# A change to a kernel

A Trainium2 kernel in raw Bass. Each change is traced through the code before it is run; then its result is given, and at the end why.

## The inputs

The reference program's inputs, by name, type and shape:

~~~text
L0_attn_hidden_states: float32 [8, 2048, 256]
L0_attn_W_in: float32 [256, 1288]
L0_attn_conv_w: float32 [768, 4]
L0_attn_conv_b: float32 [768]
L0_attn_dt_bias: float32 [8]
L0_attn_A_log: float32 [8]
L0_attn_D: float32 [8]
L0_attn_norm_w: float32 [512]
L0_attn_W_out: float32 [512, 256]
L0_ffn_gate_w: float32 [256, 8]
L0_ffn_gate_b: float32 [8]
L0_ffn_expert_w: float32 [8, 256, 256]
L0_ffn_expert_b: float32 [8, 256]
L0_c: float32 [8, 256]
L0_wmod: float32 [256, 1536]
~~~

## The kernel

This version passes the check below. Parts that the changes do not touch are left out, as marked.

~~~python
from contextlib import ExitStack
import numpy as np
import concourse.bass as bass
from concourse import mybir
ALU = mybir.AluOpType
ACT = mybir.ActivationFunctionType
AX = mybir.AxisListType
F32 = mybir.dt.float32
F32R = mybir.dt.float32r
BF16 = mybir.dt.bfloat16
P = 128
def adaln_mamba_moe(nc, x_in, w_in, conv_w, conv_b, dt_bias, a_log, d_skip, norm_w, w_out,
                    gate_w, gate_b, exp_w, exp_b, c_in, w_mod, out):
    NB, L, DM = x_in.shape
    DI = w_out.shape[0]
    NH = a_log.shape[0]
    HD = DI // NH
# ... lines 18 to 21 left out
    KT = DM // P
    FT = CD // P
    XT = DI // P
    T = 4
    GT = T * P
    HT = GT // 2
# ... lines 28 to 30 left out
    HALO = 4
# ... lines 32 to 37 left out
    NH2 = 3
    assert NS == P and DI == 512 and DM == 256 and FT == 6 and TAPS == 4 and 3 * NE <= 32
    CX = DI
    WC = CX + CD
    EC = NE * DM
# ... lines 43 to 45 left out
    with ExitStack() as ctx:
        def sb(name, shape, dt=F32):
            return ctx.enter_context(nc.sbuf_tensor(name, shape, dt))
        def bank(name, n=1):
# ... lines 50 to 55 left out
        py = bank("py")
        pe_ = bank("pe", 2)
# ... lines 58 to 66 left out
        e_hi = sb("e_hi", [P, KT, EC], F32R)
        e_lo = sb("e_lo", [P, KT, EC], F32R)
        wo_hi = sb("wo_hi", [P, XT, DM], F32R)
        wo_lo = sb("wo_lo", [P, XT, DM], F32R)
        eb3 = sb("eb3", [P, T, DM], F32R)
# ... lines 72 to 81 left out
        gates = sb("gates", [P, 2, 2, DM])
        rows = sb("rows", [32 + T * NH, 2 * DM])
        xin = sb("xin", [P, T, DM])
# ... lines 85 to 120 left out
        x2 = sb("x2", [P, NX2, DM])
        xres = sb("xres", [P, 2, DM])
# ... lines 123 to 126 left out
        xn2 = sb("xn2", [P, 2, DM])
        h2f = sb("h2f", [P, KT, 2 * P])
        h2_hi = sb("h2_hi", [P, NH2, KT, 2 * P], F32R)
        h2_lo = sb("h2_lo", [P, NH2, KT, 2 * P], F32R)
# ... lines 131 to 142 left out
        eacc = sb("eacc", [P, T, DM])
        ex = sb("ex", [P, 2, NP, DM])
# ... lines 145 to 161 left out
        S = {name: sem(name) for name in (
            "hT", "dtm", "dt2", "ft", "z", "cs", "G", "xT", "yoff", "ydiag", "state", "wout", "ssr", "ss", "h2T", "lgm", "lg2", "wgT", "bias", "expD", "expA", "gt",
# ... lines 164 to 181 left out
        grow, cs_rows = rows[0:NB], slice(32, 32 + T * NH)
        csR = rows[cs_rows, 0:2 * P].rearrange("p (a n) -> p a n", a=2)
        lm_flat = lm[:, 0].rearrange("p h n -> p (h n)")
        gsgn, gabs = (lm_flat[0:NB, i * 2 * DM:(i + 1) * 2 * DM] for i in range(2))
        stage_w = feat[:, 1].rearrange("p f n -> p (f n)")[:, 0:KT * WC].rearrange("p (k n) -> p k n", k=KT)
        gz_flat = gz[:].rearrange("p a f n -> p (a f n)")
        stage_m = [gz_flat[:, 6 * DM * k:6 * DM * (k + 1)] for k in range(KT)]
# ... lines 189 to 197 left out
        class Tile:
            def __init__(self, n):
# ... lines 200 to 203 left out
                self.tok = slice(self.t * P, (self.t + 1) * P)
                self.half = slice(self.j * P, (self.j + 1) * P)
# ... lines 206 to 208 left out
        def proj_bank(x, i):
            return pe_ if x.g == 0 and i % 2 else pa
# ... lines 211 to 220 left out
        for k in range(KT):
            loads[s_c].append((stage_m[k][:, 0:2 * DM], w_mod[k * P:(k + 1) * P, 0:2 * DM]))
            loads[s_mod].append((stage_m[k][:, 2 * DM:6 * DM], w_mod[k * P:(k + 1) * P, 2 * DM:6 * DM]))
# ... lines 224 to 237 left out
        for half in range(2):
            late.append((d_fm[half * HD:(half + 1) * HD], d_halves[:, :, half].to_broadcast([HD, XT])))
# ... lines 240 to 243 left out
        def _(sp):
# ... lines 245 to 272 left out
            def load_E(sp, x):
# ... lines 274 to 277 left out
                for half in range(2):
                    sp.dma_start(ebc[half * HD:(half + 1) * HD].rearrange("p (f n) -> p f n", n=P),
                                 rows[:, :, half].to_broadcast([HD, XT, P])).then_inc(s_E, 16)
# ... lines 281 to 309 left out
        def _(pool):
# ... lines 311 to 332 left out
                pool.tensor_tensor(ve1[:], mv1[:, :, 1], eps[:], ALU.add).then_inc(S["n_ve"], 1)
            def n_rstd(pool, x):
                pool.wait_ge(S["n_ve"], x.g + 1)
                if x.g >= 1:
                    pool.wait_ge(S["n_xn"], x.n)
                pool.tensor_tensor(rstd1[:], ve1[:], neghalf[:], ALU.pow).then_inc(S["n_rstd"], 1)
            def n_lo(pool, x):
                pool.wait_ge(S["n_hi"], x.pair + 1)
                if x.g >= 1:
                    pool.wait_ge(S["halo"], 2 * x.g)
                if x.g >= 2:
                    pool.wait_ge(S["z"], 2 * (x.g - 1))
                cols = slice(HALO + x.t * P, HALO + (x.t + 2) * P)
                pool.tensor_tensor(h_lo[:, x.q, :, cols], hf[:], h_hi[:, x.q, :, cols].bitcast(F32), ALU.subtract).then_inc(S["n_lo"], 1)
            def halo(pool, x):
                if x.g >= 2:
                    pool.wait_ge(S["ft"], FT * (x.g - 1))
                if x.g % GPB == 0:
                    none = zero[:, 0:KT * HALO].rearrange("p (k n) -> p k n", k=KT)
                    pool.tensor_copy(h_hi[:, x.q, :, 0:HALO], none).then_inc(S["halo"], 1)
                    pool.tensor_copy(h_lo[:, x.q, :, 0:HALO], none).then_inc(S["halo"], 1)
                else:
                    pool.wait_ge(S["n_hi"], 2 * x.g)
                    pool.wait_ge(S["n_lo"], 2 * x.g)
                    pool.tensor_copy(h_hi[:, x.q, :, 0:HALO], h_hi[:, 1 - x.q, :, GT:GT + HALO].bitcast(F32)).then_inc(S["halo"], 1)
                    pool.tensor_copy(h_lo[:, x.q, :, 0:HALO], h_lo[:, 1 - x.q, :, GT:GT + HALO].bitcast(F32)).then_inc(S["halo"], 1)
            def xs_(pool, x):
                pool.wait_ge(S["xt"], x.n + 1)
                pool.wait_ge(S["e3"], x.g + 1)
                if x.n >= 1:
                    pool.wait_ge(S["state"], x.n)
                pool.tensor_tensor(xs[:], xt[:], spread(e3[:, x.q, 0, x.t], NH, HD), ALU.mult).then_inc(S["xs"], 1)
            def xd_(pool, x):
                pool.wait_ge(S["silu"], 3 * (x.g + 1))
                if x.n >= 1:
                    pool.wait_ge(S["y2"], x.n)
                pool.tensor_tensor(xd[:].rearrange("p (f n) -> p f n", n=P), feat[:, x.q, 0:XT, x.tok], spread(d_fm[:], XT, P), ALU.mult).then_inc(S["xd"], 1)
            def scd_(pool, x):
                pool.wait_ge(S["e3"], x.g + 1)
                if x.n >= 1:
                    pool.wait_ge(S["S"], x.n)
                    pool.wait_ge(S["yoff"], x.n)
                    pool.wait_ge(S["scd"], x.n)
                pool.tensor_tensor(state[:, x.j], state_before(x), spread(e3[:, x.q, 1, x.t], NH, HD), ALU.mult).then_inc(S["scd"], 1)
            def y2_(pool, x):
                pool.wait_ge(S["y1"], x.n + 1)
                pool.wait_ge(S["xd"], x.n + 1)
                pool.tensor_tensor(y4[:, x.j], y4[:, x.j], xd[:], ALU.add).then_inc(S["y2"], 1)
            def rs_(pool, x):
                pool.wait_ge(S["sse"], x.n + 1)
                if x.n >= 2:
                    pool.wait_ge(S["x2"], x.n - 1)
                pool.tensor_tensor(rs[:, x.j:x.j + 1], ssq[:, x.j:x.j + 1], neghalf[:, 0:1], ALU.pow).then_inc(S["rs"], 1)
            def x2r_(pool, x):
                pool.wait_ge(S["x2"], x.n + 1)
                pool.wait_ge(s_xres[x.j], 16 * (x.pair + 1))
                pool.tensor_tensor(x2[:, x.n % NX2], x2[:, x.n % NX2], xres[:, x.j], ALU.add).then_inc(S["x2r"], 1)
            def ve2_(pool, x):
                pool.wait_ge(S["ag2"], x.n + 2)
                if x.n >= 2:
                    pool.wait_ge(S["rstd2"], x.pair)
                pool.tensor_tensor(ve2[:], mv2[:, :, 1], eps[:, 0:2], ALU.add).then_inc(S["ve2"], 1)
            def rstd2_(pool, x):
                pool.wait_ge(S["ve2"], x.pair + 1)
                if x.n >= 2:
                    pool.wait_ge(S["xn2"], x.n)
                pool.tensor_tensor(rstd2[:], ve2[:], neghalf[:, 0:2], ALU.pow).then_inc(S["rstd2"], 1)
# ... lines 400 to 406 stand in the diff
                pool.wait_ge(S["exA"], 2 * (x.n + 1))
                pool.tensor_tensor(ex[:, x.j, 0:2], ex[:, x.j, 0:2], ex[:, x.j, 2:4], ALU.add).then_inc(S["exs"], 1)
            def exb_(pool, x):
                pool.wait_ge(S["exs"], x.n + 1)
                pool.tensor_tensor(ex[:, x.j, 0], ex[:, x.j, 0], ex[:, x.j, 1], ALU.add).then_inc(S["exb"], 1)
            def eall_(pool, x):
                pool.wait_ge(S["exD"], 4 * (x.n + 1))
                pool.wait_ge(S["exb"], x.n + 1)
                pool.tensor_tensor(ex[:, x.j, 0], ex[:, x.j, 0], eacc[:, x.t], ALU.add).then_inc(S["eall"], 1)
            def og_(pool, x):
                pool.wait_ge(S["eall"], x.n + 1)
                if x.batch >= 1:
                    pool.wait_ge(S["gtE"], x.batch)
                pool.tensor_tensor(ex[:, x.j, 0], ex[:, x.j, 0], gate_of(x.batch, 1), ALU.mult).then_inc(S["og"], 1)
            def out_(pool, x):
                pool.wait_ge(S["og"], x.n + 1)
                pool.tensor_tensor(x2[:, x.n % NX2], ex[:, x.j, 0], x2[:, x.n % NX2], ALU.add).then_inc(S["out"], 1)
            do(n_ve, pool, 0)
            do(n_rstd, pool, 0)
            do(n_lo, pool, 0)
            do(halo, pool, 0)
            do(n_lo, pool, 2)
            for k in range(KT):
                for i in range(2):
                    cols = slice(i * EC // 2, (i + 1) * EC // 2)
                    pool.wait_ge(ACT0.sem, ACT0.at[f"ehi{2 * k + i}"])
                    pool.tensor_tensor(e_lo[:, k, cols], stage_e[k][:, cols], e_hi[:, k, cols].bitcast(F32),
                                       ALU.subtract).then_inc(POOL0.sem, 1)
            pool.wait_ge(s_late, 16 * len(late))
            pool.wait_ge(ACT0.sem, ACT0.at["g0"])
            for n in range(0, NTILE + 16, T):
                do(rs_, pool, n - 8)
                do(xs_, pool, n - 6)
                do(scd_, pool, n - 6)
                do(out_, pool, n - 14)
                do(xd_, pool, n - 6)
                do(y2_, pool, n - 6)
                do(exs_, pool, n - 13)
                do(x2r_, pool, n - 8)
                do(xd_, pool, n - 5)
                do(exb_, pool, n - 13)
                do(eall_, pool, n - 13)
                do(og_, pool, n - 13)
                do(exs_, pool, n - 12)
                do(rs_, pool, n - 7)
                do(out_, pool, n - 13)
                do(halo, pool, n, T)
                do(x2r_, pool, n - 7)
                do(exb_, pool, n - 12)
                do(xs_, pool, n - 5)
                do(ve2_, pool, n - 8)
                do(y2_, pool, n - 5)
                do(h2lo_, pool, n - 10)
                do(rstd2_, pool, n - 8)
                do(eall_, pool, n - 12)
                do(og_, pool, n - 12)
                do(rs_, pool, n - 6)
                do(scd_, pool, n - 5)
                do(out_, pool, n - 12)
                do(exs_, pool, n - 11)
                do(n_ve, pool, n, T)
                do(exb_, pool, n - 11)
                do(n_rstd, pool, n, T)
                do(eall_, pool, n - 11)
                do(h2lo_, pool, n - 8)
                do(og_, pool, n - 11)
                do(rs_, pool, n - 5)
# ... lines 474 to 493 left out
        def _(act):
# ... lines 495 to 507 left out
            def n_h(act, x):
# ... lines 509 to 513 left out
                for k in range(KT):
                    last = act.activation(hf[:, k], pa[:, 0, k * HT:(k + 1) * HT], ACT.Identity,
                                          bias=modT[:, x.batch, 0, k:k + 1], scale=modT[:, x.batch, 1, k:k + 1])
                last.then_inc(S["n_h"], 1)
# ... lines 518 to 584 left out
            def decay(h0, h1):
                def step(act, x):
                    act.wait_ge(s_L[x.j], 16 * (x.pair + 1))
                    for h in range(h0, h1):
                        last = act.activation(lm[:, x.j, h], lm[:, x.j, h], ACT.Relu, scale=-1.0, bias=e3in[:, x.q, 0, x.t, h:h + 1])
                    last.then_inc(S["L"], 1)
                return step
            def decay_exp(h0, h1):
                def step(act, x):
                    use_table("natural_log_exp_and_others")
                    act.wait_ge(S["L"], 2 * x.n + h1 // 4)
                    act.wait_ge(S["lndt"], x.g + 1)
                    for h in range(h0, h1):
                        last = act.activation(lm[:, x.j, h], lm[:, x.j, h], ACT.Exp, scale=-1.0, bias=lndt[:, x.q, x.t, h:h + 1])
                    last.then_inc(S["Lx"], 1)
                return step
            def xt_(act, x):
                act.wait_ge(S["xT"], x.n + 1)
                if x.n >= 1:
                    act.wait_ge(S["ydiag"], x.n)
                    act.wait_ge(S["xs"], x.n)
                act.activation(xt[:], px[:, 0], ACT.Copy).then_inc(S["xt"], 1)
            def sq_(act, x):
                act.wait_ge(S["y4"], x.n + 1)
                if x.n >= 1:
                    act.wait_ge(S["ssr"], x.n)
                act.activation(ysq[:], y4[:, x.j], ACT.Square, scale=DI ** -0.5).then_inc(S["sq"], 1)
            def sre_(act, x):
                act.wait_ge(S["ssr"], x.n + 1)
                act.activation(yrow[:], pd[:, 1, DM:DM + P], ACT.Copy, scale=1.0 / 32).then_inc(S["red"], 1)
            def yhi_(act, x):
                act.wait_ge(S["y4"], x.n + 1)
                if x.n >= 1:
                    act.wait_ge(S["wout"], x.n)
                act.activation(y_hi[:], y4[:, x.j], ACT.Copy).then_inc(S["y_hi"], 1)
            def h2(act, x):
                act.wait_ge(S["h2T"], x.pair + 1)
                if x.n == 0:
                    act.wait_ge(DVE0.sem, DVE0.at["m31"])
                if x.pair >= 1:
                    act.wait_ge(S["h2hi"], x.pair)
                    act.wait_ge(S["h2lo"], x.pair)
                    act.wait_ge(S["lgm"], x.pair)
                for k in range(KT):
                    last = act.activation(h2f[:, k], pd[:, 0, k * 2 * P:(k + 1) * 2 * P], ACT.Identity,
                                          bias=modT[:, x.batch, 2, k:k + 1], scale=modT[:, x.batch, 3, k:k + 1])
                last.then_inc(S["h2e"], 1)
            def lge(act, x):
                act.wait_ge(S["lgm"], x.pair + 1)
                act.activation(xn2[:, 0, 0:P], pd[:, 0, 0:P], ACT.Copy).then_inc(S["lge"], 1)
            def gexp(act, x):
                use_table("natural_log_exp_and_others")
                act.wait_ge(S["lgx"], 2 * (x.g + 1))
                if x.g >= 1:
                    act.wait_ge(S["gate"], 8 * x.g)
                act.activation(pexp[:], lgt[:], ACT.Exp).then_inc(S["gexp"], 1)
            def gtE(act, x):
                b = next_gates(x)
                if b:
                    act.wait_ge(S["gt"], b)
                    if b >= 2:
                        act.wait_ge(S["x2"], GPB * T * (b - 1))
                        act.wait_ge(S["og"], GPB * T * (b - 1))
                    act.activation(gates[:, b % 2].rearrange("p a n -> p (a n)"), pe_[:, 1], ACT.Copy).then_inc(S["gtE"], 1)
            def wT_(act, x):
                act.wait_ge(S["wgT"], x.g + 1)
                if x.g >= 1:
                    act.wait_ge(S["bias"], 2 * x.g)
                act.activation(wgT[:], pe_[:, 1, 0:P], ACT.Copy).then_inc(S["wTe"], 1)
            def bias_(act, x):
                act.wait_ge(S["bias"], x.pair + 1)
                if x.n >= T:
                    act.wait_ge(S["eall"], x.n - 2)
                act.activation(eacc[:, x.t:x.t + 2].rearrange("p t n -> p (t n)"), pe_[:, 1], ACT.Copy).then_inc(S["biasE"], 1)
# ... lines 659 to 669 stand in the diff
                return step
            ca0, ca1, ca2, ca3, ca4, ca5 = (cacc(i) for i in range(FT))
            si0, si1, si2 = (silu(i) for i in range(3))
            La, Lb = decay(0, 4), decay(4, 8)
            Lxa, Lxb = decay_exp(0, 4), decay_exp(4, 8)
            xA0, xA1 = exA(0), exA(1)
            def e_first(act, i):
                loaded(act, s_exp)
                cols = slice(i % 2 * EC // 2, (i % 2 + 1) * EC // 2)
                act.activation(e_hi[:, i // 2, cols], stage_e[i // 2][:, cols], ACT.Copy).then_inc(ACT0.sem, 1)
            def bias_loads(act, i):
                for r in bias_rows[2 * i:2 * i + 2]:
                    act.dma_start(stage_b[r:r + NE], exp_b).then_inc(s_bias, 16)
            do(n_h, act, 0)
            do(dte, act, 0)
            do(n_h, act, 2)
            do(dte, act, 2)
            act.wait_ge(s_vec, 16 * n_vec)
            do(exp_u, act, 0)
            do(ln_w, act, 0)
            do(ca0, act, 0)
            act.wait_ge(POOL0.sem, POOL0.at["bz"])
            bias_loads(act, 0)
            do(ca1, act, 0)
            bias_loads(act, 1)
            do(ln_dt, act, 0)
            do(ca2, act, 0)
            bias_loads(act, 2)
            do(csT_rows, act, 0)
            do(decays, act, 0)
            do(ca3, act, 0)
            bias_loads(act, 3)
            do(si0, act, 0)
            do(ca4, act, 0)
            bias_loads(act, 4)
            do(si1, act, 0)
            do(ca5, act, 0)
            bias_loads(act, 5)
            e_first(act, 0)
            do(si2, act, 0)
            e_first(act, 1)
            do(gzs, act, 0)
            e_first(act, 2)
            do(gzs, act, 2)
            e_first(act, 3)
            loaded(act, s_wo)
            act.wait_ge(s_late, 16 * len(late))
            for k in range(XT):
                act.activation(wo_hi[:, k], stage_wo[:, k], ACT.Copy, scale=nw[:, k:k + 1]).then_inc(ACT0.sem, 1)
            act.wait_ge(PE0.sem, PE0.at["g0"])
            act.activation(gates[:, 0].rearrange("p a n -> p (a n)"), py[:, 0], ACT.Copy).then_inc(ACT0.sem, 1)
            for n in range(0, NTILE + 16, T):
                do(bt_, act, n - 7)
                do(yhi_, act, n - 8)
                do(xA1, act, n - 13)
                do(La, act, n - 6)
                do(lge, act, n - 10)
                do(sre_, act, n - 8)
                do(dte, act, n - 2, T)
                do(Lxa, act, n - 6)
                do(gexp, act, n - 12)
                do(xt_, act, n - 6)
                do(exp_u, act, n - 4, T)
                do(gtE, act, n - 12)
                do(ca0, act, n - 4, T)
                do(Lb, act, n - 6)
                do(yhi_, act, n - 7)
# ... lines 737 to 795 left out
        def _(dve):
# ... lines 797 to 875 left out
                    dve.wait_ge(S["M"], x.n)
                dve.tensor_tensor(gs[:], py[:, 0, 0:P], tri[:], ALU.mult).then_inc(S["gs"], 1)
            def M_(dve, x):
                dve.wait_ge(S["Lx"], 2 * (x.n + 1))
                dve.wait_ge(S["gs"], x.n + 1)
                dve.tensor_tensor(lm[:, x.j], lm[:, x.j], rep(gs[:], NH, P), ALU.mult).then_inc(S["M"], 1)
            def y1_(dve, x):
                dve.wait_ge(S["yoff"], x.n + 1)
                dve.wait_ge(s_E, 32 * (x.n + 1))
                if x.n >= 2:
                    dve.wait_ge(S["y_hi"], x.n - 1)
                    dve.wait_ge(S["y_lo"], x.n - 1)
                    dve.wait_ge(S["sq"], x.n - 1)
                dve.tensor_tensor(y4[:, x.j], px[:, 0], ebc[:], ALU.mult).then_inc(S["y1"], 1)
            def y3_(dve, x):
                dve.wait_ge(S["ydiag"], x.n + 1)
                dve.wait_ge(S["y2"], x.n + 1)
                dve.tensor_tensor(y4[:, x.j], py[:, 0], y4[:, x.j], ALU.add).then_inc(S["y3"], 1)
            def y4_(dve, x):
                dve.wait_ge(S["y3"], x.n + 1)
                dve.wait_ge(S["gzs"], x.pair + 1)
                y = y4[:, x.j].rearrange("p (f n) -> p f n", n=P)
                dve.tensor_tensor(y, y, gz[:, x.pair % NGZ, :, x.half], ALU.mult).then_inc(S["y4"], 1)
            def S_(dve, x):
                dve.wait_ge(S["state"], x.n + 1)
                dve.wait_ge(S["scd"], x.n + 1)
                if (x.n + 1) % (GPB * T) == 0:
                    dve.memset(state[:, x.j], 0.0).then_inc(S["S"], 1)
                else:
                    dve.tensor_tensor(state[:, x.j], px[:, 0], state[:, x.j], ALU.add).then_inc(S["S"], 1)
            def ylo_(dve, x):
                dve.wait_ge(S["y_hi"], x.n + 1)
                if x.n >= 1:
                    dve.wait_ge(S["wout"], x.n)
                dve.tensor_tensor(y_lo[:], y4[:, x.j], y_hi[:].bitcast(F32), ALU.subtract).then_inc(S["y_lo"], 1)
            def sse_(dve, x):
                dve.wait_ge(S["ss"], x.n + 1)
                dve.wait_ge(S["wout"], x.n + 1)
                if x.n >= 2:
                    dve.wait_ge(S["rs"], x.n - 1)
                dve.tensor_scalar(ssq[:, x.j:x.j + 1], pd[:, 1, DM + P:DM + P + 1], EPS, None, ALU.add).then_inc(S["sse"], 1)
            def x2_(dve, x):
                dve.wait_ge(S["wout"], x.n + 1)
                dve.wait_ge(S["rs"], x.n + 1)
                if x.batch >= 1:
                    dve.wait_ge(S["gtE"], x.batch)
                elif x.n == 0:
                    dve.wait_ge(ACT0.sem, ACT0.at["g0"])
                    dve.wait_ge(POOL0.sem, POOL0.at["elo3"])
                if x.n >= NX2:
                    dve.wait_ge(s_out[x.n % NX2], 16 * (x.n // NX2))
                dve.scalar_tensor_tensor(out=x2[:, x.n % NX2], in0=pd[:, 1, 0:DM], scalar=rs[:, x.j:x.j + 1],
                                         in1=gate_of(x.batch, 0), op0=ALU.mult, op1=ALU.mult).then_inc(S["x2"], 1)
            def st2_(dve, x):
                dve.wait_ge(S["x2r"], x.n + 1)
                dve.bn_stats(st2[:, x.j], x2[:, x.n % NX2]).then_inc(S["st2"], 1)
            def ag2_(dve, x):
                dve.wait_ge(S["st2"], x.n + 1)
                if x.n >= 2:
                    dve.wait_ge(S["ve2"], x.pair)
                dve.bn_aggr(mv2[:, x.j], st2[:, x.j]).then_inc(S["ag2"], 1)
            def xn2_(dve, x):
                dve.wait_ge(S["rstd2"], x.pair + 1)
                if x.n >= 2:
                    dve.wait_ge(S["lg2"], x.pair)
                dve.tensor_scalar(xn2[:, x.j], x2[:, x.n % NX2], mv2[:, x.j, 0:1], rstd2[:, x.j:x.j + 1],
                                  ALU.subtract, ALU.mult).then_inc(S["xn2"], 1)
# ... lines 943 to 949 stand in the diff
                if x.g >= 1:
                    dve.wait_ge(S["gexp"], x.g)
                dve.tensor_tensor(lgt[:, x.t:x.t + 2], pd[:, 0, P:P + 2 * NE].rearrange("p (t e) -> p t e", t=2), rep(gb_rep[:], 2, NE),
                                  ALU.add).then_inc(S["lg"], 1)
            def lgx_(dve, x):
                dve.wait_ge(S["lg"], 2 * (x.g + 1))
                dve.tensor_reduce(gmax[:], lgt[:], AX.X, ALU.max).then_inc(S["lgx"], 1)
                dve.wait_ge(S["lgx"], 2 * x.g + 1)
                dve.tensor_tensor(lgt[:], lgt[:], spread(gmax[:], T, NE), ALU.subtract).then_inc(S["lgx"], 1)
            def gate_(dve, x):
                dve.wait_ge(S["gexp"], x.g + 1)
                dve.tensor_reduce(gsum[:], pexp[:], AX.X, ALU.add).then_inc(S["gate"], 1)
                dve.wait_ge(S["gate"], 8 * x.g + 1)
                dve.reciprocal(grec[:], gsum[:]).then_inc(S["gate"], 1)
                dve.wait_ge(S["gate"], 8 * x.g + 2)
                dve.tensor_tensor(pr[:], pexp[:], spread(grec[:], T, NE), ALU.mult).then_inc(S["gate"], 1)
                dve.wait_ge(S["gate"], 8 * x.g + 3)
                dve.scalar_tensor_tensor(out=wsel[:], in0=pr[:], scalar=THRESHOLD, in1=pr[:], op0=ALU.is_ge, op1=ALU.mult).then_inc(S["gate"], 1)
                dve.wait_ge(S["gate"], 8 * x.g + 4)
                dve.tensor_reduce(wsum[:], wsel[:], AX.X, ALU.add).then_inc(S["gate"], 1)
                dve.wait_ge(S["gate"], 8 * x.g + 5)
                dve.scalar_tensor_tensor(out=wsum[:], in0=wsum[:], scalar=0.0, in1=wsum[:], op0=ALU.is_equal, op1=ALU.add).then_inc(S["gate"], 1)
                dve.wait_ge(S["gate"], 8 * x.g + 6)
                dve.reciprocal(wrec[:], wsum[:]).then_inc(S["gate"], 1)
                dve.wait_ge(S["gate"], 8 * x.g + 7)
                if x.g >= 2:
                    dve.wait_ge(S["exA"], 2 * T * (x.g - 1))
                    dve.wait_ge(S["exD"], 4 * T * (x.g - 1))
                dve.tensor_tensor(wg[:, x.q], wsel[:], spread(wrec[:], T, NE), ALU.mult).then_inc(S["gate"], 1)
            def wg3_(dve, x):
                dve.wait_ge(S["gate"], 8 * (x.g + 1))
                if x.g >= 1:
                    dve.wait_ge(S["wgT"], x.g)
                dve.tensor_copy(wg3[:, :, 0:2], wg[:, x.q, :, None, :].to_broadcast([P, T, 2, NE])).then_inc(S["wg3"], 1)
                dve.wait_ge(S["wg3"], 2 * x.g + 1)
# ... lines 985 to 996 stand in the diff
                                                 in1=eacc[:, x.t], op0=ALU.mult, op1=ALU.add).then_inc(S["exD"], 1)
                return step
            tA0, tA1, tA2, tA3, tA4, tA5 = (tap(i, 0) for i in range(FT))
            tB0, tB1, tB2, tB3, tB4, tB5 = (tap(i, 1) for i in range(FT))
            tC0, tC1, tC2, tC3, tC4, tC5 = (tap(i, 2) for i in range(FT))
            xD0, xD1 = exD(0), exD(1)
            def split_w(dve, s_part, cols):
                loaded(dve, s_part)
                dve.tensor_copy(w_hi[:, :, cols], stage_w[:, :, cols]).then_inc(DVE0.sem, 1)
                dve.wait_ge(DVE0.sem, DVE0.at["fhi" if s_part is s_feat else "zhi"])
                dve.tensor_tensor(w_lo[:, :, cols], stage_w[:, :, cols], w_hi[:, :, cols].bitcast(F32), ALU.subtract).then_inc(DVE0.sem, 1)
            def modulation(dve, js):
                for j in js:
                    for k in range(KT):
                        c0 = (j * KT + k) * NB
                        dve.tensor_scalar(modT[:, :, j, k], pd[:, 0, c0:c0 + NB], float(j % 2), None, ALU.add).then_inc(DVE0.sem, 1)
            for t in range(T):
                do(n_st, dve, t)
            for t in range(T):
                do(n_ag, dve, t)
            for t in range(T):
                do(n_xn, dve, t)
            dve.wait_ge(PE0.sem, PE0.at["mod01"])
            modulation(dve, (0, 1))
            do(n_hi, dve, 0)
            dve.tensor_reduce(sel[:], ident[:].rearrange("p (a k c h) -> p a h k c", a=2, k=2, c=4)[:, :, :, :, 0], AX.X, ALU.add).then_inc(DVE0.sem, 1)
            split_w(dve, s_feat, slice(CX, WC))
            do(n_hi, dve, 2)
            dve.wait_ge(s_vec, 16 * n_vec)
            do(dtb, dve, 0)
            do(dtb, dve, 2)
            do(nabs_, dve, 0)
            split_w(dve, s_z, slice(0, CX))
            do(w1_, dve, 0)
            do(dts_, dve, 0)
            do(tA0, dve, 0)
            do(tB0, dve, 0)
            do(tC0, dve, 0)
            do(tA1, dve, 0)
            do(tB1, dve, 0)
            do(tC1, dve, 0)
            do(tA2, dve, 0)
            do(tB2, dve, 0)
            do(tC2, dve, 0)
            do(cse_, dve, 0)
            do(es_, dve, 0)
            do(tA3, dve, 0)
            do(tB3, dve, 0)
            do(tC3, dve, 0)
            do(tA4, dve, 0)
            do(tB4, dve, 0)
            do(tC4, dve, 0)
            do(tA5, dve, 0)
            do(tB5, dve, 0)
            do(tC5, dve, 0)
            dve.wait_ge(PE0.sem, PE0.at["mod23"])
            modulation(dve, (2, 3))
            dve.tensor_scalar(gsgn, px[0:NB, 0], 0.0, 2.0, ALU.is_ge, ALU.mult).then_inc(DVE0.sem, 1)
            dve.tensor_scalar(gabs, px[0:NB, 0], -1.0, None, ALU.mult).then_inc(DVE0.sem, 1)
            dve.wait_ge(DVE0.sem, DVE0.at["abs"])
            dve.scalar_tensor_tensor(out=gabs, in0=gabs, scalar=0.25, in1=px[0:NB, 0], op0=ALU.max, op1=ALU.max).then_inc(DVE0.sem, 1)
            dve.wait_ge(DVE0.sem, DVE0.at["max"])
            dve.scalar_tensor_tensor(out=grow, in0=gsgn, scalar=-1.0, in1=gabs, op0=ALU.add, op1=ALU.mult).then_inc(DVE0.sem, 1)
            dve.tensor_copy(wg3[:, :, 3], rep(zero[:, 0:NE], T, NE)).then_inc(DVE0.sem, 1)
            dve.tensor_reduce(tmask[:], ident[:].rearrange("p (t n) -> p t n", t=T), AX.X, ALU.add).then_inc(DVE0.sem, 1)
            dve.tensor_reduce(is_lo, ident[:].rearrange("p (t n) -> p t n", t=T)[:, :, NE:2 * NE], AX.XY, ALU.add).then_inc(DVE0.sem, 1)
# ... lines 1063 to 1183 left out
        def _(pe):
            def mm_(o, l, r, start, stop):
                return pe.matmul(o, lhsT=l, rhs=r, start=start, stop=stop, skip_group_check=True)
            def split(o, ahi, alo, bhi, blo, cols, kt=KT):
                for k in range(kt):
                    for i, (l, r) in enumerate(((ahi(k), bhi), (ahi(k), blo), (alo(k), bhi))):
                        last = mm_(o, l, r[:, k, cols], k == 0 and i == 0, k == kt - 1 and i == 2)
                return last
            def hT_(pe, x):
# ... lines 1193 to 1199 left out
                for k in range(KT):
                    for j in range(2):
                        last = pe.transpose(pa[:, 0, (2 * k + j) * P:(2 * k + j + 1) * P], xin[:, x.t + j, k * P:(k + 1) * P], ident[:])
                last.then_inc(S["hT"], 1)
            def by_rows(o, w, h):
                for a in range(2):
                    for k in range(KT):
                        part = slice((2 * a + k) * 32, (2 * a + k + 1) * 32)
                        last = mm_(o[part, 0:P], w[:, k], h[:, k, a * P:(a + 1) * P], True, True)
                return last
# ... lines 1210 to 1222 left out
            def ft(i):
                def step(pe, x):
# ... lines 1225 to 1238 left out
                    cols = slice(CX + FTS[i] * P, CX + (FTS[i] + 1) * P)
                    for a in range(2):
                        for k in range(KT):
                            for c, (l, r) in enumerate(((w_hi, h_hi), (w_hi, h_lo), (w_lo, h_hi))):
                                last = mm_(proj_bank(x, i)[:, a, 0:HALO + HT], l[:, k, cols], r[:, x.q, k, a * HT:a * HT + HALO + HT],
                                           k == 0 and c == 0, k == KT - 1 and c == 2)
                    last.then_inc(S["ft"], 1)
                return step
            def z_(pe, x):
# ... lines 1248 to 1255 left out
                tok = slice(HALO + x.t * P, HALO + (x.t + 2) * P)
                for f in range(XT):
                    o = proj_bank(x, x.t // 2)[:, f // 2, f % 2 * 2 * P:(f % 2 + 1) * 2 * P]
                    for k in range(KT):
                        for c, (l, r) in enumerate(((w_hi, h_hi), (w_hi, h_lo), (w_lo, h_hi))):
                            last = mm_(o, l[:, k, f * P:(f + 1) * P], r[:, x.q, k, tok], k == 0 and c == 0, k == KT - 1 and c == 2)
                last.then_inc(S["z"], 1)
# ... lines 1263 to 1279 left out
            def xT_(pe, x):
# ... lines 1281 to 1285 left out
                for f in range(XT):
                    last = pe.transpose(px[:, 0, f * P:(f + 1) * P], feat[:, x.q, f, x.tok], ident[:])
                last.then_inc(S["xT"], 1)
            def yoff_(pe, x):
# ... lines 1290 to 1292 left out
                for f in range(XT):
                    cols = slice(f * P, (f + 1) * P)
                    last = mm_(px[:, 0, cols], state_before(x)[:, cols], feat[:, x.q, XT + 1, x.tok], True, True)
                last.then_inc(S["yoff"], 1)
            def ydiag_(pe, x):
# ... lines 1298 to 1300 left out
                for h in range(NH):
                    half = slice(h % 2 * HD, (h % 2 + 1) * HD)
                    last = mm_(py[half, 0, h // 2 * P:(h // 2 + 1) * P], xt[:, h * HD:(h + 1) * HD], lm[:, x.j, h], True, True)
                last.then_inc(S["ydiag"], 1)
# ... lines 1305 to 1309 left out
            def wout_(pe, x):
# ... lines 1311 to 1315 left out
                    pe.wait_ge(S["x2"], x.n)
                split(pd[:, 1, 0:DM], lambda k: y_hi[:, k * P:(k + 1) * P], lambda k: y_lo[:, k * P:(k + 1) * P], wo_hi, wo_lo,
                      slice(0, DM), XT).then_inc(S["wout"], 1)
            def ssr_(pe, x):
                pe.wait_ge(S["sq"], x.n + 1)
                if x.n >= 1:
                    pe.wait_ge(S["x2"], x.n)
                for f in range(XT):
                    last = mm_(pd[f * 32:(f + 1) * 32, 1, DM:DM + P], tri[:, P - 1:P].to_broadcast([P, 32]), ysq[:, f * P:(f + 1) * P], True, True)
                last.then_inc(S["ssr"], 1)
            def ss_(pe, x):
                pe.wait_ge(S["red"], x.n + 1)
                mm_(pd[:, 1, DM + P:DM + P + 1], yrow[:], tri[:, P - 1:P], True, True).then_inc(S["ss"], 1)
            def h2T_(pe, x):
                pe.wait_ge(S["xn2"], x.n + 2)
                if x.pair == 0:
                    pe.wait_ge(DVE0.sem, DVE0.at["m31"])
                else:
                    pe.wait_ge(S["lg"], x.pair)
                for k in range(KT):
                    for j in range(2):
                        c0 = (2 * k + j) * P
                        last = pe.transpose(pd[:, 0, c0:c0 + P], xn2[:, j, k * P:(k + 1) * P], ident[:])
                last.then_inc(S["h2T"], 1)
            def lgm_(pe, x):
                if x.n == 0:
                    loaded(pe, s_exp)
                pe.wait_ge(S["h2e"], x.pair + 1)
                by_rows(pd[:, 0], wgate, h2f).then_inc(S["lgm"], 1)
            def lg2(pe, x):
                pe.wait_ge(S["lge"], x.pair + 1)
                mm_(pd[:, 0, P:P + 2 * NE], xn2[:, 0, 0:P], sel[:].rearrange("p a h -> p (a h)"), True, True).then_inc(S["lg2"], 1)
            def gt_(pe, x):
                b = next_gates(x)
                if b:
                    pe.wait_ge(S["exA"], 2 * T * x.g)
                    mm_(pe_[:, 1], ident[0:NB, b:b + 1].to_broadcast([NB, P]), grow, True, True).then_inc(S["gt"], 1)
            def wgT_(pe, x):
                if x.g == 0:
                    pe.wait_ge(DVE0.sem, DVE0.at[f"eb{T - 1}"])
                if next_gates(x):
                    pe.wait_ge(S["gtE"], next_gates(x))
                elif x.g >= 1:
                    pe.wait_ge(S["exA"], 2 * T * x.g)
                pe.wait_ge(S["wg3"], 2 * (x.g + 1))
                pe.transpose(pe_[:, 1, 0:P], wg3[:].rearrange("p t a e -> p (t a e)").bitcast(F32), ident[:]).then_inc(S["wgT"], 1)
            def bias_(pe, x):
                pe.wait_ge(S["wTe"], x.g + 1)
                if x.n >= 1:
                    pe.wait_ge(S["exA"], 2 * x.n)
                mm_(pe_[:, 1], wgT[:], eb3[:, x.t:x.t + 2].rearrange("p t n -> p (t n)"), True, True).then_inc(S["bias"], 1)
            def experts(i):
                def step(pe, x):
                    pe.wait_ge(S["h2hi"], x.pair + 1)
                    pe.wait_ge(S["h2lo"], x.pair + 1)
                    if x.n == 0:
                        pe.wait_ge(POOL0.sem, POOL0.at["elo3"])
                    if i == 0:
                        if x.n >= 1:
                            pe.wait_ge(S["exD"], 4 * x.n)
                    elif i == 1:
                        pe.wait_ge(S["biasE"], x.pair + 1)
                        if x.j:
                            pe.wait_ge(S["exA"], 2 * x.n)
                    elif i == 2:
                        pe.wait_ge(S["exD"], 4 * x.n + 2)
                    else:
                        pe.wait_ge(S["exA"], 2 * x.n + 1)
# ... lines 1384 to 1390 stand in the diff
            pe.wait_ge(s_cond, 16)
            pe.wait_ge(POOL0.sem, POOL0.at["ident"])
            for k in range(KT):
                last = pe.transpose(px[:, 0, k * NB:(k + 1) * NB], c_rows[:, k * P:(k + 1) * P], ident[0:NB, 0:NB])
            last.then_inc(PE0.sem, 1)
            loaded(pe, s_c)
            pe.wait_ge(ACT0.sem, ACT0.at["silu_c"])
            def modulation(pe, js):
                for j, m in js:
                    for c in range(KT):
                        o = (j * KT + c) * NB
                        for k in range(KT):
                            last = mm_(pd[:, 0, o:o + NB], stage_m[k][:, m * DM + c * P:m * DM + (c + 1) * P], scT[:, k], k == 0, k == KT - 1)
                last.then_inc(PE0.sem, 1)
            modulation(pe, ((0, 0), (1, 1)))
            do(hT_, pe, 0)
            do(dtm, pe, 0)
            do(hT_, pe, 2)
            do(dt2, pe, 0)
            do(dtm, pe, 2)
            do(dt2, pe, 2)
            do(ft0, pe, 0)
            do(ft1, pe, 0)
            do(ft2, pe, 0)
            loaded(pe, s_mod)
            for j, m in enumerate((2, 5)):
                for k in range(KT):
                    last = mm_(px[0:NB, 0, j * DM:(j + 1) * DM], scT[:, k], stage_m[k][:, m * DM:(m + 1) * DM], k == 0, k == KT - 1)
            last.then_inc(PE0.sem, 1)
            do(cs_, pe, 0)
            do(ft3, pe, 0)
            pe.wait_ge(DVE0.sem, DVE0.at["m11"])
            modulation(pe, ((2, 3), (3, 4)))
            do(ft4, pe, 0)
            do(ft5, pe, 0)
            do(z_, pe, 0)
            do(z_, pe, 2)
            pe.wait_ge(DVE0.sem, DVE0.at["grow"])
            mm_(py[:, 0], ident[0:NB, 0:1].to_broadcast([NB, P]), grow, True, True).then_inc(PE0.sem, 1)
            for n in range(0, NTILE + 16, T):
                do(ydiag_, pe, n - 7)
                do(gt_, pe, n - 12)
                do(lg2, pe, n - 10)
                do(xT_, pe, n - 6)
                do(dt2, pe, n - 2, T)
                do(wout_, pe, n - 8)
                do(ft0, pe, n - 4, T)
                do(ss_, pe, n - 8)
                do(e2, pe, n - 13)
                do(G_, pe, n - 6)
                do(wgT_, pe, n - 12)
                do(yoff_, pe, n - 6)
                do(bias_, pe, n - 12)
                do(ft1, pe, n - 4, T)
                do(e1, pe, n - 12)
                do(e0, pe, n - 12)
                do(state_, pe, n - 6)
                do(ssr_, pe, n - 7)
                do(ydiag_, pe, n - 6)
                do(xT_, pe, n - 5)
                do(e3_, pe, n - 12)
                do(ft2, pe, n - 4, T)
                do(ss_, pe, n - 7)
                do(wout_, pe, n - 7)
                do(G_, pe, n - 5)
                do(e2, pe, n - 12)
# ... lines 1457 to 1522 left out
~~~

## The check

Each version is built for the chip and then run in the instruction-level simulator with its race detector on. The run must end, and the outputs must be finite and agree with the reference within bounds. A version can fail by a data race, a semaphore race, a deadlock, NaN or inf, wrong values, a read of memory that it has not written, or a refusal by the build. The simulator fills memory that was never written with NaN and refuses most reads of bytes that still belong to an earlier tile.

## Change 1, to the kernel above

~~~diff
--- before.py
+++ after.py
@@ -400,7 +400,7 @@
             def h2lo_(pool, x):
                 pool.wait_ge(S["h2hi"], x.pair + 1)
                 if x.pair >= NH2:
-                    pool.wait_ge(S["expA"], 4 * (x.pair - NH2 + 1))
+                    pool.wait_ge(S["expA"], 8 * (x.pair - NH2 + 1))
                 pool.tensor_tensor(h2_lo[:, x.pair % NH2], h2f[:], h2_hi[:, x.pair % NH2].bitcast(F32),
                                    ALU.subtract).then_inc(S["h2lo"], 1)
             def exs_(pool, x):
@@ -659,11 +659,11 @@
             def exA(i):
                 def step(act, x):
                     act.wait_ge(S["gate"], 8 * (x.g + 1))
-                    act.wait_ge(S["expA"], 2 * x.n + i + 1)
                     if x.n >= 2:
                         act.wait_ge(S["out"], x.n - 1)
                     for e in range(2):
                         c = 4 * i + 2 + e
+                        act.wait_ge(S["expA"], 4 * x.n + 2 * i + e + 1)
                         last = act.activation(ex[:, x.j, 2 * i + e], pe_[:, 1, e * DM:(e + 1) * DM], ACT.Copy,
                                               scale=wg[:, x.q, x.t, c:c + 1])
                     last.then_inc(S["exA"], 1)
@@ -943,7 +943,7 @@
             def h2hi_(dve, x):
                 dve.wait_ge(S["h2e"], x.pair + 1)
                 if x.pair >= NH2:
-                    dve.wait_ge(S["expA"], 4 * (x.pair - NH2 + 1))
+                    dve.wait_ge(S["expA"], 8 * (x.pair - NH2 + 1))
                 dve.tensor_copy(h2_hi[:, x.pair % NH2], h2f[:]).then_inc(S["h2hi"], 1)
             def lg_(dve, x):
                 dve.wait_ge(S["lg2"], x.pair + 1)
@@ -985,12 +985,12 @@
                 dve.tensor_tensor(wg3[:, :, 2], wg[:, x.q], wg3[:, :, 1].bitcast(F32), ALU.subtract).then_inc(S["wg3"], 1)
             def exD(i):
                 def step(dve, x):
-                    dve.wait_ge(S["expD"], 2 * x.n + i + 1)
                     if i == 0:
                         dve.wait_ge(S["biasE"], x.pair + 1)
                         dve.wait_ge(S["gate"], 8 * (x.g + 1))
                     for e in range(2):
                         c = 4 * i + e
+                        dve.wait_ge(S["expD"], 4 * x.n + 2 * i + e + 1)
                         if 2 * i + e:
                             dve.wait_ge(S["exD"], 4 * x.n + 2 * i + e)
                         dve.scalar_tensor_tensor(out=eacc[:, x.t], in0=pe_[:, 0, e * DM:(e + 1) * DM], scalar=wg[:, x.q, x.t, c:c + 1],
@@ -1384,7 +1384,7 @@
                     for e in range(2):
                         last = split(pe_[:, i % 2, e * DM:(e + 1) * DM], lambda k: h2_hi[:, x.pair % NH2, k, x.half], lambda k: h2_lo[:, x.pair % NH2, k, x.half],
                                      e_hi, e_lo, slice((2 * i + e) * DM, (2 * i + e + 1) * DM))
-                    last.then_inc(S["expA" if i % 2 else "expD"], 1)
+                        last.then_inc(S["expA" if i % 2 else "expD"], 1)
                 return step
             ft0, ft1, ft2, ft3, ft4, ft5 = (ft(i) for i in range(FT))
             e0, e1, e2, e3_ = (experts(i) for i in range(NP))
~~~

### Trace

1. The diff, hunk by hunk.
 - `h2lo_`: wait on `expA` for `h2_lo` slot reuse, factor 4 to 8.
 - `exA`: one wait per step becomes one per `e`, `4n+2i+e+1`; it reads `pe_[:, 1]`.
 - `h2hi_`: factor 4 to 8, for `h2_hi` slots.
 - `exD`: one wait per `e`, on `expD`; it reads `pe_[:, 0]`.
 - `experts`: the increment moves inside `for e in range(2)`.

2. Do the counts match? `experts(0)` and `experts(2)` now give 2 each to `expD`, so 4 a tile; `experts(1)` and `experts(3)` give 4 a tile to `expA`. For n=0, i=0, e=0 and 1, `exD` waits for 1 and 2; i=1 waits for 3 and 4. For n=5, i=1, e=1 it waits for 20+2+1+1=24, which is the last increment of tile 5. `exA` has the same form. Each value is met by the matmul group of that very half. The counts agree.

3. Do the `h2_hi` and `h2_lo` slots stay protected? With `NH2 = 3`, pair 3 reuses slot 0 and waits `expA >= 8`, which is tiles 0 and 1 at 4 each. Pair 4 waits for 16, the end of tile 3. The final `expA` increment of a tile is in `experts(3)`. The PE calls show e2 of a tile one round after e3_ (`do(e3_, pe, n - 12)`, then `do(e2, pe, n - 12)`). Is e2's read of `h2_hi` then outside the guard? The old wait 4 named the same last instruction, the end of e3_ for the odd tile, so the guarded instant is unchanged; lines 1457 onward, with the odd tile's calls, are left out. The order e1, e0, e3_, e2 also keeps `expA` rising as i=1 then i=3, and `expD` as i=0 then i=2. The new factor moves nothing.

4. Is a target bank overwritten before it is read? `experts(2)` waits `exD >= 4n+2`, both reads of i=0. `experts(3)` waits `exA >= 2n+1`, and `exA` still increments once after its second activation. e0 of tile n waits `exD >= 4n`. Reuse across steps closes.

5. Do the two halves of one step now overlap? In `experts(1)` at n=0, PE runs `split` on `pe_[:, 1, 0:256]`: KT=2 times 3, six matmuls, the last taking `expA` to 1. It then goes straight to six matmuls on `pe_[:, 1, 256:512]`, with no wait between. `pe_ = bank("pe", 2)`, and `pe_[:, 1]` is 2*256 fp32 columns, 2 KiB, one bank. Both halves cover all 128 partitions, so all four quadrants.

6. What does ACT do at `expA = 1`? `exA(0)` needs `gate >= 8`, already true because `wgT_` waited for `wg3`, which waited for `gate`; for n<2 there is no `out` wait. Its e=0 activation therefore starts reading columns 0:256 of that bank while PE may still be writing columns 256:512. Nothing orders this read with the second six matmuls: ACT asks for 2 only before e=1. The old wait `expA >= 1` came after both halves.

7. Do disjoint columns excuse it? The PSUM page of the Trainium skill states that a TensorE write and a ScalarE or VectorE read in one bank and quadrant at once collide, disjoint columns included, with an error and mostly wrong read data. The kernel elsewhere keeps this rule: `sse_` reads column DM+P of `pd[:, 1]` yet waits `wout`, whose writes land in columns 0:256 of the same bank.

8. The DVE side, n=0, i=0: `expD >= 1` releases the read of `pe_[:, 0, 0:256]`. The `biasE` wait is met, since e1 precedes e0 on PE and waits `biasE >= 1`; `gate` is met too. PE meanwhile writes `pe_[:, 0, 256:512]`. In a middle trip, n=5, i=2, `expD >= 23` is all that `exD` itself asks of `expD` before e=0. The last tile has the same shape.

9. Could `start=True` on the second half damage the first? It clears the bank's bits, not its data, and the first half's group is finished. The values stay intact apart from the collision.

10. Weighing. Counts, slot reuse and progress hold; no new wait forms a cycle, as each names an earlier or current PE group. The fault is the unordered PE write against ACT and DVE reads in one bank, open from tile 0. The forecast is a PSUM bank conflict reported as a race.

Verdict before the run: it fails with a data race (chance of passing: 6 in 100).

### Result

The version failed with a data race.

~~~text
PsumBankConflict: PSUM bank conflict (core 0): DVE READ(pe) and the earlier PE WRITE(pe) both use PSUM bank 6, partitions 0-31, and nothing orders them: the earlier instruction is PE instruction #600 and engine DVE is only synchronized with PE instructions through #594.
Prior Instruction I-29126 :  PE Matmult out=[dt.float32@pe_set+256:[[1024, 128], [1, 256]]] in=[dt.float32r@e_hi_set+2304:[[4096, 128], [1, 256]], dt.float32r@h2_lo_set+256:[[1536, 128], [1, 128]]] start_tensor_calc=False stop_tensor_calc=True tile_size=(128, 128) tile_position=(0, 0)  update:S[expD]++1
Current Instruction I-17367 : DVE TensorScalarPtr wait:S[expD]>=1 out=[dt.float32@eacc_set:[[1024, 128], [1, 256]]] in=[dt.float32@pe_set:[[1024, 128], [1, 256]], dt.float32@wg_set:[[64, 128], [1, 1]], dt.float32@eacc_set:[[1024, 128], [1, 256]]] op0=AluOpType.mult reverse0=False op1=AluOpType.add reverse1=False apply_transpose=False is_tensor_scalar_addr=False is_scalar_tensor_tensor=True is_tensor_tensor_scan=False negate_second_output=False  update:S[exD]++1
~~~

## Why change 1 failed

Another version passed the same check. Against the failing version (the hunks that bear on the fault; 2 others are left out):

~~~diff
--- before.py
+++ after.py
@@ -659,11 +659,11 @@
             def exA(i):
                 def step(act, x):
                     act.wait_ge(S["gate"], 8 * (x.g + 1))
+                    act.wait_ge(S["expA"], 2 * x.n + i + 1)
                     if x.n >= 2:
                         act.wait_ge(S["out"], x.n - 1)
                     for e in range(2):
                         c = 4 * i + 2 + e
-                        act.wait_ge(S["expA"], 4 * x.n + 2 * i + e + 1)
                         last = act.activation(ex[:, x.j, 2 * i + e], pe_[:, 1, e * DM:(e + 1) * DM], ACT.Copy,
                                               scale=wg[:, x.q, x.t, c:c + 1])
                     last.then_inc(S["exA"], 1)
@@ -985,12 +985,12 @@
                 dve.tensor_tensor(wg3[:, :, 2], wg[:, x.q], wg3[:, :, 1].bitcast(F32), ALU.subtract).then_inc(S["wg3"], 1)
             def exD(i):
                 def step(dve, x):
+                    dve.wait_ge(S["expD"], 2 * x.n + i + 1)
                     if i == 0:
                         dve.wait_ge(S["biasE"], x.pair + 1)
                         dve.wait_ge(S["gate"], 8 * (x.g + 1))
                     for e in range(2):
                         c = 4 * i + e
-                        dve.wait_ge(S["expD"], 4 * x.n + 2 * i + e + 1)
                         if 2 * i + e:
                             dve.wait_ge(S["exD"], 4 * x.n + 2 * i + e)
                         dve.scalar_tensor_tensor(out=eacc[:, x.t], in0=pe_[:, 0, e * DM:(e + 1) * DM], scalar=wg[:, x.q, x.t, c:c + 1],
@@ -1382,9 +1382,9 @@
                     else:
                         pe.wait_ge(S["exA"], 2 * x.n + 1)
                     for e in range(2):
-                        last = split(pe_[:, i % 2, e * DM:(e + 1) * DM], lambda k: h2_hi[:, x.pair % NH2, k, x.half], lambda k: h2_lo[:, x.pair % NH2, k, x.half],
-                                     e_hi, e_lo, slice((2 * i + e) * DM, (2 * i + e + 1) * DM))
-                        last.then_inc(S["expA" if i % 2 else "expD"], 1)
+                        last = split(pe_[:, i % 2, e * DM:(e + 1) * DM], lambda k: h2_hi[:, x.pair % NH2, k, x.half],
+                                     lambda k: h2_lo[:, x.pair % NH2, k, x.half], e_hi, e_lo, slice((2 * i + e) * DM, (2 * i + e + 1) * DM))
+                    last.then_inc(S["expA" if i % 2 else "expD"], 1)
                 return step
             ft0, ft1, ft2, ft3, ft4, ft5 = (ft(i) for i in range(FT))
             e0, e1, e2, e3_ = (experts(i) for i in range(NP))
~~~

The inner loop of `experts` put `last.then_inc(S["expA" if i % 2 else "expD"], 1)` after each half. PE finishes the `e = 0` group of `experts(0)` on `pe_[:, 0, 0:256]`, raises `expD` to 1, and goes on with no wait to six matmuls on columns 256:512 of the same bank. DVE waits for `4 * x.n + 2 * i + e + 1`, which is 1, and reads columns 0:256.

The message agrees. I-29126 writes `pe_set+256`. Its `e_hi_set+2304` is 2048 + 256, so k = 1 of expert 1, and `stop_tensor_calc=True` with `expD`++ marks the last matmul of the second half. I-17367 reads `pe_set` after `expD>=1`. DVE is ordered through #594, the writer is #600, six later.

The rule is in the message and the PSUM page: two engines in one bank and quadrant need an order, disjoint columns included.

The repair puts the increment after the `e` loop, and `dve.wait_ge(S["expD"], 2 * x.n + i + 1)` and its `expA` twin ahead of both reads. Every read then follows both halves, which cures this overlap. The ACT pair on `pe_[:, 1]` had the same gap; its conflict is likely, but not reported.

A chip would be harmed when the accesses overlap: the page gives a `PSUM_COLLISION` error and mostly wrong data for the reader. Not run.

The trace in hindsight. The forecast was right. Steps 5, 7 and 8 decided it: one bank for both halves, disjoint columns no excuse, and the DVE read released by `expD >= 1`, the very pair reported.

Step 3 is false in "e2 of a tile one round after e3_": both quoted calls use `n - 12`, so they stand in the same round, e2 later. Step 8 is false in "n=5, i=2, `expD >= 23`": `exD` is built only for i = 0 and 1, and 23 is 20 + 2 + 0 + 1, so i = 1, e = 0. Neither touches the finding.

Step 3 left the odd tile's calls to left-out lines. The result confirms the DVE overlap; it does not show the ACT one of step 6.

To carry over. When a semaphore increment is moved inside a loop to release a consumer on another engine sooner, check whether the producer's next trip writes the same PSUM bank and quadrant: disjoint columns do not separate a TensorE write from a VectorE or ScalarE read.
